# A change to a kernel

A Trainium2 kernel in raw Bass. Each change is traced through the code before it is run; then its result is given, and at the end why.

## The inputs

From the reference program:

~~~python
kernel_name = 'mk_audio_tower_d1_tok_audfeat512_r4_8bbcc0'
~~~

The reference program's inputs, by name, type and shape:

~~~text
x: float32 [8, 750, 128]
L0_tok_WQ: float32 [3, 128, 128]
L0_tok_WK: float32 [3, 128, 128]
L0_tok_WV: float32 [3, 128, 128]
L0_tok_BQ: float32 [128]
L0_tok_BK: float32 [128]
L0_tok_BV: float32 [128]
L0_attn_expand: float32 [128, 544]
L0_attn_project: float32 [256, 128]
L0_attn_position_bias_mult: float32 []
L0_ffn_router_w: float32 [64, 128]
L0_ffn_w1: float32 [512, 128]
L0_ffn_b1: float32 [512]
L0_ffn_w2: float32 [128, 512]
L0_ffn_b2: float32 [128]
~~~

## The kernel

This version passes the check below. Parts that the changes do not touch are left out, as marked.

~~~python
from contextlib import ExitStack
import concourse.bass as bass
from concourse import mybir
F32 = mybir.dt.float32
BF16 = mybir.dt.bfloat16
U32 = mybir.dt.uint32
ALU = mybir.AluOpType
ACT = mybir.ActivationFunctionType
AX = mybir.AxisListType
P = 128
B, LX = 8, 750
TAPS = 3
L = LX - TAPS + 1
NT = -(-L // P)
LP = NT * P
REST = L - (NT - 1) * P
XREST = LX - (NT - 1) * P
HALF = L // 2
NH, DH = 8, 16
GH = 4
NG = NH // GH
KS = 6 * DH
KM = KS + 2
STEPS = NG * 2 * NT
LAG = 16
RING = 12
def rows(t):
    return P if t < NT - 1 else REST
def token_attention(nc, ctx, hall, x, wq, wk, wv, bq, bk, bv):
    def sb(name, shape, dt):
        return ctx.enter_context(nc.sbuf_tensor(name, shape, dt))
    def psum(name, shape, dt):
        return ctx.enter_context(nc.psum_tensor(name, shape, dt))
    def sem(name):
        return ctx.enter_context(nc.semaphore(name))
    w_sb = {n: sb("w_" + n, [P, TAPS, P], F32) for n in "qkv"}
    b_col = {n: sb("b_" + n, [P, 1], F32) for n in "qk"}
    bv_row = sb("bv_row", [P, P], F32)
    ident = sb("ident", [P, P], F32)
    ident_bf = sb("ident_bf", [P, P], BF16)
    x_in = sb("x_in", [P, NT, P], F32)
    xT = sb("xT", [P, 2, LX + 2], F32)
    elu_exp = sb("elu_exp", [P, 2, HALF], F32)
    elu_neg = sb("elu_neg", [P, 2, HALF], F32)
    elu_out = sb("elu_out", [P, 2, HALF], F32)
    resid = sb("resid", [P, 2, HALF], F32)
    parts = {n: sb("parts_" + n, [P, 3, LP], BF16) for n in "qk"}
    q_rep = sb("q_rep", [KM, 2, NH, LP], BF16)
    k_rep = sb("k_rep", [KM, 2, NH, LP], BF16)
    v_z = sb("v_z", [P, 4 * P], F32)
    v_exp = sb("v_exp", [P, 4 * P], F32)
    v_neg = sb("v_neg", [P, 4 * P], F32)
    v_hat = sb("v_hat", [P, 2, NT * NH, 32], F32)
    probs = sb("probs", [P, RING, HALF], F32)
    out_T = sb("out_T", [P, NG, LP], F32)
    inv_sum = sb("inv_sum", [P, 2, 4 * GH], F32)
    neg_max = sb("neg_max", [P, NH * NT], F32)
    max_parts = sb("max_parts", [P, P], BF16)
    max_T = sb("max_T", [2 * GH * NT, P], BF16)
    ps_max = psum("ps_max", [P, 2, 2, 512], F32)
    ps_st = psum("ps_st", [P, 2, 512], F32)
    ps_pv = psum("ps_pv", [P, 512], F32)
    ps_misc = psum("ps_misc", [P, 512], F32)
    scratch = {n: nc.dram_tensor("scratch_" + n, (3, DH, NH, LP), BF16, kind="Internal").ap() for n in "qk"}
    loaded = sem("a_loaded")
    ident_set = sem("a_ident_set")
    ones_set = sem("a_ones_set")
    padded = sem("a_padded")
    x_loaded = sem("a_x_loaded")
    x_turned = sem("a_x_turned")
    xT_ready = sem("a_xT_ready")
    qk_full = sem("a_qk_full")
    qk_exp = sem("a_qk_exp")
    qk_neg = sem("a_qk_neg")
    qk_elu = sem("a_qk_elu")
    part_1 = sem("a_part_1")
    qk_resid = sem("a_qk_resid")
    part_2 = sem("a_part_2")
    qk_split = sem("a_qk_split")
    ident_steps = sem("a_ident_steps")
    scr_done = sem("a_scr_done")
    rep_done = [sem(f"a_rep_done{g}") for g in range(NG)]
    sc_full = sem("b_sc_full")
    sc_max = sem("b_sc_max")
    mx_hi = sem("b_mx_hi")
    mx_split = sem("b_mx_split")
    mx_turned = sem("b_mx_turned")
    mx_copied = sem("b_mx_copied")
    mx_rows = [sem(f"b_mx_rows{g}") for g in range(NG)]
    v_full = sem("b_v_full")
    v_biased = sem("b_v_biased")
    v_exped = sem("b_v_exped")
    v_negd = sem("b_v_negd")
    v_ready = sem("b_v_ready")
    st_full = sem("c_st_full")
    p_ready = sem("c_p_ready")
    pv_done = sem("c_pv_done")
    pv_copied = sem("c_pv_copied")
    o_turned = sem("c_o_turned")
    o_inv = sem("c_o_inv")
    o_done = sem("c_o_done")
    block = ctx.enter_context(nc.Block())
    PADDED = 7
    LOOP0, LOOPS = 1, 3
    def run(eng, body):
        for it in (-1, 0):
            body(it, it % 2, (True, it >= 0, False))
        with eng.Fori(0, LOOPS) as r:
            for u in range(2):
                body(r * 2 + (LOOP0 + u), (LOOP0 + u) % 2, (True, True, True))
        for it in (B - 1, B):
            body(it, it % 2, (False, it < B, True))
    def probs_step(it, s, stages):
        _, b, b1 = stages
        if s < LAG:
            return (it - 1, s + STEPS - LAG) if b1 else None
        return (it, s - LAG) if b and s < STEPS else None
    def first_of(it):
        return isinstance(it, int) and it < 0
    def misc(it, task):
        return ps_max[:, task % 4 // 2, task % 2, :] if first_of(it) else ps_misc
    def wait_apart(eng, sem, value):
        if not isinstance(value, int):
            value = eng.to_reg(value)
            eng.wait_ge(loaded, 16 * 6)
        eng.wait_ge(sem, value)
    @block.sync
    def _(sp):
        sp.dma_start(x_in[:, 0:NT - 1, :], x[0, 0:(NT - 1) * P, :].rearrange("(t p) c -> p t c", p=P)).then_inc(x_loaded, 16)
        sp.dma_start(x_in[0:XREST, NT - 1, :], x[0, (NT - 1) * P:LX, :]).then_inc(x_loaded, 16)
        for n, w in (("q", wq), ("k", wk), ("v", wv)):
            sp.dma_start(w_sb[n][:, :, :], w.rearrange("t i o -> i t o")).then_inc(loaded, 16)
        for n, b in (("q", bq), ("k", bk)):
            sp.dma_start(b_col[n][:, :], b.rearrange("(c o) -> c o", o=1)).then_inc(loaded, 16)
        sp.dma_start(bv_row[:, :], bass.AP(tensor=bv.tensor, offset=0, ap=[[0, P], [1, P]])).then_inc(loaded, 16)
        def replicate(odd, g):
            gs = slice(GH * g, GH * g + GH)
            for n, rep in (("q", q_rep), ("k", k_rep)):
                for r0, n_terms in ((0, 3), (3 * DH, 2), (5 * DH, 1)):
                    part = {0: 0, 3 * DH: 1, 5 * DH: 2}[r0] if n == "q" else 0
                    step = 0 if n == "q" else DH * NH * LP
                    src = bass.AP(tensor=scratch[n].tensor, offset=part * DH * NH * LP + GH * g * LP,
                                  ap=[[step, n_terms], [NH * LP, DH], [1, GH * LP]])
                    sp.dma_start(rep[r0:r0 + n_terms * DH, odd, gs, :], src).then_inc(rep_done[g], 16)
        def maxima_rows(it, odd, g):
            wait_apart(sp, mx_copied, it * NG + g + 1)
            for j in range(2):
                sp.dma_start(q_rep[KS + j:KS + j + 1, odd, GH * g:GH * g + GH, :],
                             max_T[j * GH * NT:(j + 1) * GH * NT, :]).then_inc(mx_rows[g], 16)
        def body(it, odd, stages):
            a, b, b1 = stages
            nxt = 1 - odd
            if a and not (isinstance(it, int) and it < 0):
                wait_apart(sp, x_turned, (it + 1) * 2)
                sp.dma_start(x_in[:, 0:NT - 1, :],
                             x[bass.ds(it + 1, 1), 0:(NT - 1) * P, :].rearrange("b (t p) c -> p (b t) c", p=P)).then_inc(x_loaded, 16)
                sp.dma_start(x_in[0:XREST, NT - 1, :],
                             x[bass.ds(it + 1, 1), (NT - 1) * P:LX, :].rearrange("b p c -> p (b c)")).then_inc(x_loaded, 16)
            if b:
                if b1:
                    wait_apart(sp, o_done, it * 4)
                replicate(odd, 1)
            if b1:
                maxima_rows(it - 1, nxt, 1)
            if a:
                wait_apart(sp, qk_split, (it + 1) * 4 + 4)
                if not isinstance(it, int) or it >= 0:
                    wait_apart(sp, rep_done[1], (it + 1) * 96)
                else:
                    sp.wait_ge(padded, PADDED)
                for n in "qk":
                    for j in range(3):
                        sp.dma_start(scratch[n][j].rearrange("d h l -> h d l"), parts[n][:, j, :]).then_inc(scr_done, 16)
                if b:
                    maxima_rows(it, odd, 0)
                wait_apart(sp, scr_done, (it + 1) * 96 + 96)
                if b1:
                    wait_apart(sp, p_ready, (it - 1) * 96 + 48)
                replicate(nxt, 0)
            elif b:
                maxima_rows(it, odd, 0)
        run(sp, body)
    @block.gpsimd
    def _(pool):
        pool.memset(ident[:, :], 0.0).then_inc(ident_steps, 1)
        pool.wait_ge(ident_steps, 1)
        pool.affine_select(out=ident[:, :], in_=ident[:, :], compare_op=ALU.not_equal, fill=1.0, base=0,
                           pattern=[[-1, P]], channel_multiplier=1).then_inc(ident_steps, 1)
        pool.wait_ge(ident_steps, 2)
        pool.tensor_copy(ident_bf[:, :], ident[:, :]).then_inc(ident_set, 1)
        pool.wait_ge(ident_set, 1)
        def body(it, odd, stages):
            a, b, b1 = stages
            if a:
                for i in range(4):
                    n, hh = "qk"[i // 2], i % 2
                    cols = slice(HALF * hh, HALF * hh + HALF)
                    k = (it + 1) * 4 + i + 1
                    wait_apart(pool, part_1, k)
                    pool.tensor_tensor(resid[:, i % 2, :], elu_out[:, i % 2, :], parts[n][:, 0, cols], ALU.subtract).then_inc(qk_resid, 1)
                    wait_apart(pool, part_2, k)
                    pool.tensor_tensor(parts[n][:, 2, cols], resid[:, i % 2, :], parts[n][:, 1, cols], ALU.subtract).then_inc(qk_split, 1)
                for r, nt in ((0, 4), (1, 2)):
                    wait_apart(pool, v_exped, (it + 1) * 2 + r + 1)
                    if r or not first_of(it):
                        wait_apart(pool, v_ready, (it + 1) * 2 + r)
                    pool.tensor_scalar(v_neg[:, 0:nt * P], v_exp[:, 0:nt * P], 1.0, -1.0, ALU.min, ALU.add).then_inc(v_negd, 1)
            if first_of(it):
                pool.wait_ge(v_negd, 2)
                pool.memset(k_rep[KS:KM, :, :, :], 1.0).then_inc(ones_set, 1)
                pool.wait_ge(ones_set, 1)
        run(pool, body)
    @block.scalar
    def _(act):
        act.wait_ge(loaded, 16 * 6)
        def body(it, odd, stages):
            a, b, b1 = stages
            nxt = 1 - odd
            def before(s):
                if a and s in (2, 3):
                    r = s - 2
                    lo, hi = (0, 4 * P) if r == 0 else (4 * P, LX)
                    act.wait_ge(x_turned, (it + 1) * 2 + r + 1)
                    act.copy(xT[:, nxt, lo:hi], misc(it, r)[:, 0:hi - lo]).then_inc(xT_ready, 1)
                if a and s in (4, 6, 8, 10):
                    i = (s - 4) // 2
                    act.wait_ge(qk_full, (it + 1) * 4 + i + 1)
                    if i >= 2 or not first_of(it):
                        act.wait_ge(qk_neg, (it + 1) * 4 + i - 1)
                    act.activation(elu_exp[:, i % 2, :], misc(it, 2 + i)[:, 0:HALF], ACT.Exp,
                                   bias=b_col["qk"[i // 2]][:, 0:1]).then_inc(qk_exp, 1)
                if a and s in (6, 8, 10, 12):
                    i = (s - 6) // 2
                    act.wait_ge(qk_elu, (it + 1) * 4 + i + 1)
                    if not first_of(it) and i % 2 == 0:
                        act.wait_ge(scr_done, (it + 1) * 96)
                    act.copy(parts["qk"[i // 2]][:, 0, HALF * (i % 2):HALF * (i % 2) + HALF], elu_out[:, i % 2, :]).then_inc(part_1, 1)
                if a and s in (7, 9, 11, 13):
                    i = (s - 7) // 2
                    act.wait_ge(qk_resid, (it + 1) * 4 + i + 1)
                    act.copy(parts["qk"[i // 2]][:, 1, HALF * (i % 2):HALF * (i % 2) + HALF], resid[:, i % 2, :]).then_inc(part_2, 1)
                first_half = (s - LAG + STEPS - 8) % STEPS
                if first_half % 6 == 0 and (b1 if s < LAG + 8 else b):
                    i, cb = first_half // 6, it - 1 if s < LAG + 8 else it
                    act.wait_ge(pv_done, cb * STEPS + 6 * i + 6)
                    act.copy(out_T[:, i // 2, HALF * (i % 2):HALF * (i % 2) + HALF], ps_pv[:, 0:HALF]).then_inc(pv_copied, 1)
                if (b and s == 13) or (b1 and s == 1):
                    g, mb = (0, it) if s == 13 else (1, it - 1)
                    act.wait_ge(mx_turned, mb * NG + g + 1)
                    if g:
                        act.wait_ge(mx_rows[0], mb * 32 + 32)
                    elif b1:
                        act.wait_ge(mx_rows[1], (mb - 1) * 32 + 32)
                    act.copy(max_T[:, :], ps_misc[0:2 * GH * NT, 0:P // 2].bitcast(BF16)).then_inc(mx_copied, 1)
                if a and s in (18, 22):
                    r, nt = ((0, 4), (1, 2))[(s - 18) // 4]
                    act.wait_ge(v_biased, (it + 1) * 2 + r + 1)
                    if r or not first_of(it):
                        act.wait_ge(v_negd, (it + 1) * 2 + r)
                    act.activation(v_exp[:, 0:nt * P], v_z[:, 0:nt * P], ACT.Exp).then_inc(v_exped, 1)
            for s in range(STEPS):
                before(s)
                if (c := probs_step(it, s, stages)):
                    cb, cs = c
                    kt = cs % NT
                    for j in range(GH):
                        n = GH * cs + j
                        act.wait_ge(st_full, cb * 96 + n + 1)
                        if j == 0 and not (isinstance(cb, int) and cb == 0 and cs < 3):
                            act.wait_ge(pv_done, cb * STEPS + cs - 2)
                        act.activation(probs[0:rows(kt), n % RING, :], ps_st[0:rows(kt), n % 2, 0:HALF], ACT.Exp,
                                       scale=DH ** -0.5).then_inc(p_ready, 1)
        run(act, body)
    @block.vector
    def _(dve):
        for n in "qk":
            dve.memset(parts[n][:, :, L:LP], 0.0).then_inc(padded, 1)
        dve.memset(out_T[:, :, L:LP], 1.0).then_inc(padded, 1)
        dve.memset(neg_max[:, :], 0.0).then_inc(padded, 1)
        dve.memset(max_parts[:, :], 0.0).then_inc(padded, 1)
        dve.memset(inv_sum[:, :, :], 1.0).then_inc(o_done, 4)
        dve.memset(v_hat[:, :, :, DH:32], 0.0).then_inc(padded, 1)
        dve.wait_ge(padded, PADDED - 1)
        dve.memset(v_hat[:, :, :, DH:DH + 1], 1.0).then_inc(padded, 1)
        dve.wait_ge(loaded, 16 * 6)
        def body(it, odd, stages):
            a, b, b1 = stages
            nxt = 1 - odd
            def outputs(i, r):
                nt, k = ((4, 2)[r], 2 * i + r)
                dve.wait_ge(o_turned, (it - 1) * 4 + k + 1)
                o = ps_misc[:, 0:nt * P].rearrange("p (n d) -> p n d", d=32)
                dve.reciprocal(inv_sum[:, r, 0:nt * GH], o[:, :, DH]).then_inc(o_inv, 1)
                dve.wait_ge(o_inv, (it - 1) * 4 + k + 1)
                h = hall[:, bass.ds((it - 1) * LP + 4 * r * P, nt * P)].rearrange("p (t c) -> p t c", c=P)
                dve.tensor_tensor(h[:, :, GH * DH * i:GH * DH * (i + 1)].rearrange("p t (n d) -> p t n d", d=DH),
                                  o[:, :, 0:DH].rearrange("p (t n) d -> p t n d", t=nt),
                                  inv_sum[:, r, 0:nt * GH].rearrange("p (t n) -> p t n", t=nt).unsqueeze(3).broadcast_to([P, nt, GH, DH]),
                                  ALU.mult).then_inc(o_done, 1)
            def maxima(mb, g):
                w = GH * NT
                dve.wait_ge(sc_max, mb * 48 + 24 * g + 24)
                if not (isinstance(mb, int) and mb == 0 and g == 0):
                    dve.wait_ge(mx_turned, mb * NG + g)
                dve.tensor_copy(max_parts[:, 0:w], neg_max[:, w * g:w * g + w]).then_inc(mx_hi, 1)
                dve.wait_ge(mx_hi, mb * NG + g + 1)
                dve.tensor_tensor(max_parts[:, w:2 * w], neg_max[:, w * g:w * g + w], max_parts[:, 0:w], ALU.subtract).then_inc(mx_split, 1)
            def before(s):
                if a and s in (5, 7, 9, 11):
                    i = (s - 5) // 2
                    dve.wait_ge(qk_exp, (it + 1) * 4 + i + 1)
                    dve.tensor_scalar(elu_neg[:, i % 2, :], elu_exp[:, i % 2, :], 1.0, -1.0, ALU.min, ALU.add).then_inc(qk_neg, 1)
                    dve.wait_ge(qk_neg, (it + 1) * 4 + i + 1)
                    if i >= 2 or not first_of(it):
                        dve.wait_ge(qk_split, (it + 1) * 4 + i - 1)
                    dve.scalar_tensor_tensor(elu_out[:, i % 2, :], misc(it, 2 + i)[:, 0:HALF], b_col["qk"[i // 2]][:, 0:1],
                                             elu_neg[:, i % 2, :], ALU.add, ALU.max).then_inc(qk_elu, 1)
                if b and s == 12:
                    maxima(it, 0)
                if b1 and s == 0:
                    maxima(it - 1, 1)
                if b1 and s in (15, 16):
                    outputs(0, s - 15)
                if b1 and s in (LAG + 3, LAG + 4):
                    outputs(1, s - LAG - 3)
                if a and s in (19, 23):
                    r, nt = ((0, 4), (1, 2))[(s - 19) // 4]
                    dve.wait_ge(v_negd, (it + 1) * 2 + r + 1)
                    if b1 and r == 0:
                        dve.wait_ge(pv_done, it * STEPS)
                    dve.tensor_tensor(v_hat[:, nxt, 4 * r * NH:(4 * r + nt) * NH, 0:DH],
                                      v_z[:, 0:nt * P].rearrange("p (n d) -> p n d", d=DH),
                                      v_neg[:, 0:nt * P].rearrange("p (n d) -> p n d", d=DH), ALU.max).then_inc(v_ready, 1)
                if a and s in (17, 21):
                    r, nt = ((0, 4), (1, 2))[(s - 17) // 4]
                    dve.wait_ge(v_full, (it + 1) * 2 + r + 1)
                    if r or not first_of(it):
                        dve.wait_ge(v_ready, (it + 1) * 2 + r)
                    dve.tensor_tensor(v_z[:, 0:nt * P].rearrange("p (n d) -> p n d", d=P),
                                      misc(it, 6 + r)[:, 0:nt * P].rearrange("p (n d) -> p n d", d=P),
                                      bv_row[:, :].unsqueeze(1).broadcast_to([P, nt, P]), ALU.add).then_inc(v_biased, 1)
            for s in range(STEPS):
                before(s)
                if b:
                    for n in (2 * s, 2 * s + 1):
                        g, t, j = n // 24, n % 24 // GH, n % GH
                        col = (g * GH + j) * NT + t
                        dve.wait_ge(sc_full, it * 48 + n + 1)
                        dve.tensor_reduce(neg_max[0:rows(t), col:col + 1], ps_max[0:rows(t), n % 2, :, 0:HALF],
                                          AX.XY, ALU.max, negate=True).then_inc(sc_max, 1)
        run(dve, body)
    @block.tensor
    def _(pe):
        pe.wait_ge(ident_set, 1)
        def body(it, odd, stages):
            a, b, b1 = stages
            nxt = 1 - odd
            tenants = {}
            if not first_of(it):
                tenants[0] = (v_biased, it * 2 + 2) if a or b else (o_done, it * 4)
            def take(task, reader, value):
                k = task % 4 if first_of(it) else 0
                if k in tenants:
                    pe.wait_ge(*tenants[k])
                tenants[k] = (reader, value)
                return misc(it, task)
            def constants():
                pe.wait_ge(padded, PADDED)
                pe.wait_ge(ones_set, 1)
            def scores_T(cb, cs, j):
                g, qh, kt = cs // 12, cs % 12 // NT, cs % NT
                n, h = GH * cs + j, GH * g + j
                slot = odd if cb is it else nxt
                if not (isinstance(cb, int) and cb == 0 and n < 2):
                    pe.wait_ge(p_ready, cb * 96 + n - 1)
                if cs % 12 == 0 and j == 0:
                    pe.wait_ge(mx_rows[g], cb * 32 + 32)
                pe.matmul(ps_st[0:rows(kt), n % 2, 0:HALF], k_rep[0:KM, slot, h, kt * P:kt * P + rows(kt)],
                          q_rep[0:KM, slot, h, qh * HALF:qh * HALF + HALF], start=True, stop=True).then_inc(st_full, 1)
            def scores(n):
                g, t, j = n // 24, n % 24 // GH, n % GH
                h = GH * g + j
                if n >= 2 or not isinstance(it, int) or it > 0:
                    pe.wait_ge(sc_max, it * 48 + n - 1)
                if n % 24 == 0:
                    pe.wait_ge(rep_done[g], it * 96 + 96)
                for hh in range(2):
                    last = pe.matmul(ps_max[0:rows(t), n % 2, hh, 0:HALF], q_rep[0:KS, odd, h, t * P:t * P + rows(t)],
                                     k_rep[0:KS, odd, h, hh * HALF:hh * HALF + HALF], start=True, stop=True)
                last.then_inc(sc_full, 1)
            def apply(cb, s):
                g, kt = s // 12, s % NT
                slot = odd if cb is it else nxt
                pe.wait_ge(p_ready, cb * 96 + 4 * s + 4)
                if s == 0:
                    pe.wait_ge(v_ready, cb * 2 + 2)
                if kt == 0 and not (isinstance(cb, int) and cb == 0 and s == 0):
                    pe.wait_ge(pv_copied, cb * 4 + s // NT)
                for j in range(GH):
                    n = GH * s + j
                    last = pe.matmul(ps_pv[32 * j:32 * j + 32, 0:HALF], v_hat[0:rows(kt), slot, kt * NH + GH * g + j, :],
                                     probs[0:rows(kt), n % RING, :], start=(kt == 0), stop=(kt == NT - 1),
                                     tile_position=(0, 32 * j))
                last.then_inc(pv_done, 1)
            def turn_outputs(g, r):
                nt = (4, 2)[r]
                bank = take(0, o_done, it * 4 + 2 * g + r + 1)
                pe.wait_ge(pv_copied, (it - 1) * 4 + 2 * g + 2)
                for t in range(nt):
                    last = pe.transpose(bank[:, t * P:(t + 1) * P], out_T[:, g, (4 * r + t) * P:(4 * r + t + 1) * P], ident[:, :])
                last.then_inc(o_turned, 1)
            def turn_maxima(mb, g):
                bank = take(0, mx_copied, mb * NG + g + 1)
                pe.wait_ge(mx_split, mb * NG + g + 1)
                pe.transpose(bank[:, 0:P // 2].bitcast(BF16), max_parts[:, :], ident_bf[:, :]).then_inc(mx_turned, 1)
            def after(s):
                if b1 and s == 0:
                    turn_maxima(it - 1, 1)
                if a and s in (1, 2):
                    bank = take(s - 1, xT_ready, (it + 1) * 2 + s)
                    if s == 1:
                        pe.wait_ge(x_loaded, (it + 1) * 32 + 32)
                    for t in ((0, 1, 2, 3), (4, 5))[s - 1]:
                        n = P if t < NT - 1 else XREST
                        last = pe.transpose(bank[:, (t % 4) * P:(t % 4) * P + n], x_in[0:n, t, :], ident[0:n, 0:n])
                    last.then_inc(x_turned, 1)
                if a and s in (3, 5, 7, 9):
                    i = (s - 3) // 2
                    bank = take(2 + i, qk_elu, (it + 1) * 4 + i + 1)
                    if i == 0:
                        if first_of(it):
                            pe.wait_ge(loaded, 16 * 6)
                        pe.wait_ge(xT_ready, (it + 1) * 2 + 2)
                    for tap in range(TAPS):
                        lo = tap + HALF * (i % 2)
                        last = pe.matmul(bank[:, 0:HALF], w_sb["qk"[i // 2]][:, tap, :], xT[:, nxt, lo:lo + HALF],
                                         start=(tap == 0), stop=(tap == TAPS - 1))
                    last.then_inc(qk_full, 1)
                if b and s == 12:
                    turn_maxima(it, 0)
                if b1 and s in (14, 15):
                    turn_outputs(0, s - 14)
                if b1 and s in (LAG + 2, LAG + 3):
                    turn_outputs(1, s - LAG - 2)
                if a and s in (16, 20):
                    r, nt = ((0, 4), (1, 2))[(s - 16) // 4]
                    bank = take(6 + r, v_biased, (it + 1) * 2 + r + 1)
                    for t in range(4 * r, 4 * r + nt):
                        for tap in range(TAPS):
                            last = pe.matmul(bank[0:rows(t), (t % 4) * P:(t % 4 + 1) * P], xT[:, nxt, tap + t * P:tap + t * P + rows(t)],
                                             w_sb["v"][:, tap, :], start=(tap == 0), stop=(tap == TAPS - 1))
                    last.then_inc(v_full, 1)
            if b and not b1:
                constants()
            for s in range(STEPS):
                c = probs_step(it, s, stages)
                if c:
                    scores_T(*c, 0)
                if b:
                    scores(2 * s)
                if c:
                    scores_T(*c, 1)
                if LAG <= s < LAG + 2:
                    if b1:
                        apply(it - 1, s - LAG + STEPS - 2)
                elif c:
                    apply(c[0], c[1] - 2)
                if c:
# ... lines 469 to 475 left out
QK = 16
E2 = 256
NE, CAP = 64, 128
FFN = 512
NF = FFN // P
EPS = 1e-5
NEG = -1e30
PLACES = ([("scores", i) for i in range(NT)] + [("turn3", 0), ("logits", 0)] + [("ffn1", 0), ("ffn1", 1)]
# ... lines 484 to 486 left out
SLOT = {place: n % 4 for n, place in enumerate(PLACES)}
def gated_units(nc, ctx, hall, expand, project, pos_mult, router_T, w1_T, b1, w2_T, b2, out):
    def sb(name, shape, dt):
        return ctx.enter_context(nc.sbuf_tensor(name, shape, dt))
    def sem(name):
        return ctx.enter_context(nc.semaphore(name))
# ... lines 493 to 510 left out
    bias_fac = sb("bias_fac", [P, L], F32)
    take_out = sb("take_out", [KS, 2, 2], F32)
    half_neg = sb("half_neg", [P, NT], F32)
    mv2 = sb("mv2", [P, NT, 2], F32)
# ... lines 515 to 519 left out
    nx2T = sb("nx2T", [P, LP], F32)
    part_a = sb("part_a", [KS, L], BF16)
    left_a = sb("left_a", [KS, L], F32)
    part_b = sb("part_b", [KS, L], BF16)
    qk_rep = sb("qk_rep", [KM, 2, LP], BF16)
    gel = sb("gel", [P, 4, P], F32)
    vals = sb("vals", [P, NT, P + 1], F32)
# ... lines 527 to 562 left out
    slots = ctx.enter_context(nc.psum_tensor("slots", [P, 4, 1024], F32))
# ... lines 564 to 567 left out
    N_SETUP = 35
    S = {n: sem("g_" + n) for n in (
# ... lines 570 to 577 left out
    def run(eng, body):
        body(-1, (True, False, False))
        body(0, (True, True, False))
        body(1, (True, True, True))
        with eng.Fori(2, B - 1) as r:
            body(r, (True, True, True))
        body(B - 1, (False, True, True))
        body(B, (False, False, True))
    def wait_apart(eng, sem, value):
        if not isinstance(value, int):
            value = eng.to_reg(value)
            eng.wait_ge(loaded, 16 * 8)
        eng.wait_ge(sem, value)
    def first(it, at):
        return isinstance(it, int) and it <= at
    @block.sync
    def _(sp):
        for dst, src in ((expand_sb[:, :], expand), (project_sb[:, :, :], project.rearrange("(a p) n -> p a n", a=2)),
                         (router_sb[:, :], router_T), (w1_sb[:, :], w1_T), (w2_sb[:, :, :], w2_T.rearrange("(f p) n -> p f n", f=NF)),
                         (b1_col[:, :], b1), (b2_row[:, :], bass.AP(tensor=b2.tensor, offset=0, ap=[[0, P], [1, P]])),
                         (mult_col[:, :], bass.AP(tensor=pos_mult.tensor, offset=0, ap=[[0, P], [1, 1]]))):
            sp.dma_start(dst, src).then_inc(loaded, 16)
        def body(it, stages):
            _, y, z = stages
            if y:
                wait_apart(sp, S["y_maxT"], it + 1)
                for j in range(2):
                    sp.dma_start(qk_rep[KS + j:KS + j + 1, 0, :], nmax_T[j * NT:(j + 1) * NT, :]).then_inc(S["y_rows"], 16)
            if z:
                wait_apart(sp, S["z_out"], it)
                sp.dma_start(out[bass.ds(it - 1, 1), 0:(NT - 1) * P, :].rearrange("b (t p) c -> p (b t) c", p=P),
                             y_out[:, 0:NT - 1, :]).then_inc(S["z_stored"], 16)
                sp.dma_start(out[bass.ds(it - 1, 1), (NT - 1) * P:L, :].rearrange("b p c -> p (b c)"),
                             y_out[0:REST, NT - 1, :]).then_inc(S["z_stored"], 16)
        run(sp, body)
        sp.wait_ge(S["z_stored"], 32 * B)
    @block.gpsimd
    def _(pool):
        count = [0]
        def step(ins):
            count[0] += 1
            ins.then_inc(setup, 1)
            pool.wait_ge(setup, count[0])
        def select(t, op, fill, base, per_partition, per_column):
            step(pool.affine_select(out=t, in_=t, compare_op=op, fill=fill, base=base,
                                    pattern=[[per_column, t.shape[-1]]], channel_multiplier=per_partition))
# ... lines 624 to 644 left out
        step(pool.memset(nmax_parts[:, :], 0.0))
        step(pool.memset(qk_rep[KS:KM, 1, :], 1.0))
        pool.wait_ge(loaded, 16 * 8)
        step(pool.tensor_scalar(mult_col[:, :], mult_col[:, :], -1.0, None, ALU.mult))
# ... lines 649 to 656 left out
        def chain(sem, per, n, k, ins):
            ins.then_inc(sem, 1)
            wait_apart(pool, sem, n * per + k + 1)
        def body(it, stages):
            x, y, z = stages
            if z:
                n = it - 1
# ... lines 664 to 737 left out
    def _(act):
# ... lines 739 to 742 left out
        act.wait_ge(loaded, 16 * 8)
        def body(it, stages):
            x, y, z = stages
            if z:
                n = it - 1
                act.wait_ge(S["z_turned"], n + 1)
                if not first(it, 1):
                    act.wait_ge(S["z_f1"], n * NF)
                act.copy(nx3T[:, :], slots[:, SLOT["turn3", 0], 0:LP]).then_inc(S["z_nx3T"], 1)
                for f in range(NF):
                    act.wait_ge(S["z_f1"], n * NF + f + 1)
# ... lines 754 to 758 left out
                    if y and f == 1:
                        maxima(it)
            elif y:
                maxima(it)
            if y:
# ... lines 764 to 776 left out
            if x:
                n = it + 1
                act.wait_ge(S["x_turned"], n + 1)
                act.copy(nx2T[:, :], slots[:, SLOT["turn2", 0], 0:LP]).then_inc(S["x_nx2T"], 1)
            if y:
                act.wait_ge(S["y_turned"], it + 1)
                act.copy(attT[:, :], slots[:, SLOT["turn_att", 0], 0:LP]).then_inc(S["y_attT"], 1)
            if x:
                n = it + 1
                for j in range(2):
                    act.wait_ge(S["x_qk"], n * 2 + j + 1)
                    if n_prev(it, j):
                        act.wait_ge(S["x_rep"], n * 2 + j)
                    act.copy(part_a[:, :].rearrange("p (a l) -> p a l", a=2),
                             slots[0:KS, SLOT["qk", j], :].rearrange("p (a l) -> p a l", a=2)[:, :, 0:HALF]).then_inc(S["x_part_a"], 1)
                    act.wait_ge(S["x_left"], n * 2 + j + 1)
                    act.copy(part_b[:, :], left_a[:, :]).then_inc(S["x_part_b"], 1)
                for j, (t0, nt) in enumerate(((0, 4), (4, 2))):
                    act.wait_ge(S["x_val"], n * 2 + j + 1)
# ... lines 796 to 804 left out
        def n_prev(it, j):
            return j or not first(it, -1)
        def maxima(it):
            act.wait_ge(S["y_turned_max"], it + 1)
            if not first(it, 0):
                act.wait_ge(S["y_rows"], it * 32)
            act.copy(nmax_T[:, :], slots[0:2 * NT, SLOT["turn_max", 0], 0:P // 2].bitcast(BF16)).then_inc(S["y_maxT"], 1)
        run(act, body)
    @block.vector
    def _(dve):
# ... lines 815 to 821 left out
        dve.wait_ge(setup, N_SETUP)
        def body(it, stages):
            x, y, z = stages
            if z:
                n = it - 1
# ... lines 827 to 841 left out
            def maxima(t):
                dve.wait_ge(S["y_sc"], it * NT + t + 1)
                dve.tensor_reduce(nmax[0:rows(t), t:t + 1], slots[0:rows(t), SLOT["scores", t], 0:min(P * (t + 1), L)],
                                  AX.X, ALU.max, negate=True).then_inc(S["y_max"], 1)
# ... lines 846 to 927 left out
            def split(j):
                n = it + 1
                z_ps = slots[0:KS, SLOT["qk", j], :].rearrange("p (a l) -> p a l", a=2)[:, :, 0:HALF]
                dve.wait_ge(S["x_part_a"], n * 2 + j + 1)
                dve.scalar_tensor_tensor(left_a[:, :].rearrange("p (a l) -> p a l", a=2), part_a[:, :].rearrange("p (a l) -> p a l", a=2),
                                         take_out[:, j, 0:1], z_ps, ALU.mult, ALU.add).then_inc(S["x_left"], 1)
                dve.wait_ge(S["x_part_b"], n * 2 + j + 1)
                dve.scalar_tensor_tensor(qk_rep[0:KS, j, 0:L], part_b[:, :], take_out[:, j, 1:2], left_a[:, :],
                                         ALU.mult, ALU.add).then_inc(S["x_rep"], 1)
            if x:
# ... lines 938 to 958 left out
    def _(pe):
# ... lines 960 to 962 left out
        tenants = {}
        def body(it, stages):
            x, y, z = stages
            if not first(it, 0) and not (isinstance(it, int) and it > B - 1):
                for place, reader, value in ((("values", 0), "x_vals", it * 2 + 1), (("values", 1), "x_vals", it * 2 + 2),
                                             (("local", 0), "x_localT", it * 2 + 1), (("local", 1), "x_localT", it * 2 + 2)):
                    tenants[SLOT[place]] = (S[reader], value)
            def take(name, i, reader, value):
                k = SLOT[name, i]
                if k in tenants:
                    pe.wait_ge(*tenants[k])
                tenants[k] = (S[reader], value)
                return slots[:, k, :]
            def pieces(lo, hi):
                return [(a, min(b, hi)) for a, b in ((lo, 512), (512, 1024)) if a < min(b, hi)] if lo < 512 else [(lo, hi)]
            def turn(slot, src):
                for t in range(NT):
                    last = pe.transpose(slot[:, t * P:(t + 1) * P], src[:, t, :], ident[:, :])
                return last
            def ffn1(f):
                n = it - 1
                o = take("ffn1", f, "z_hid", n * NF + f + 1)
                for h in range(2):
                    last = pe.matmul(o[:, 512 * h:512 * h + HALF], w1_sb[:, f * P:(f + 1) * P], nx3T[:, h * HALF:(h + 1) * HALF],
                                     start=True, stop=True)
                last.then_inc(S["z_f1"], 1)
            if y:
                for t in range(NT):
# ... lines 991 to 994 left out
                    for a, b in pieces(0, w):
                        diag = b == w
                        last = pe.matmul(o[0:rows(t), a:b], qk_rep[0:KS, 0, t * P:t * P + rows(t)], qk_rep[0:KS, 1, a:b],
                                         start=True, stop=not diag)
                        if diag:
# ... lines 1000 to 1021 left out
            if y:
                for k in range(NT):
# ... lines 1024 to 1027 left out
                    for a, b in pieces(0, w):
                        diag = a == 0
                        last = pe.matmul(o[0:rows(k), a:b], qk_rep[0:KM, 1, k * P:k * P + rows(k)], qk_rep[0:KM, 0, k * P + a:k * P + b],
                                         start=True, stop=not diag)
                        if diag:
# ... lines 1033 to 1035 left out
            if z:
# ... lines 1037 to 1039 left out
                for t in range(NT):
                    for u in range(t + 1):
                        last = pe.matmul(o[:, t * NE:(t + 1) * NE], (before_bf if u == t else ones_bf)[0:rows(u), :],
                                         chosen[0:rows(u), u, :], start=(u == 0), stop=(u == t))
                for u in range(NT):
# ... lines 1045 to 1073 left out
            if x:
                for j in range(2):
# ... lines 1076 to 1078 left out
                    for h in range(2):
                        last = pe.matmul(o[0:KS, 512 * h:512 * h + HALF], qk_w[:, j, :, :].rearrange("p a c -> p (a c)"),
                                         nx2T[:, h * HALF:(h + 1) * HALF], start=True, stop=True)
                    last.then_inc(S["x_qk"], 1)
# ... lines 1083 to 1108 left out
def build(nc, x, wq, wk, wv, bq, bk, bv, expand, project, pos_mult, router_T, w1_T, b1, w2_T, b2, out):
    with ExitStack() as whole:
        hall = whole.enter_context(nc.sbuf_tensor("hall", [P, B * LP], F32))
        with ExitStack() as ctx:
            token_attention(nc, ctx, hall, x, wq, wk, wv, bq, bk, bv)
        with ExitStack() as ctx:
            gated_units(nc, ctx, hall, expand, project, pos_mult, router_T, w1_T, b1, w2_T, b2, out)
def kernel(**inputs):
    import numpy as np
    import concourse.bacc as bacc
    from concourse.bass_utils import run_bass_kernel_spmd
    def plain(name):
        return np.ascontiguousarray(inputs[name])
    nc = bacc.Bacc("TRN2", target_bir_lowering=False, num_devices=1)
    arrays = {
# ... lines 1124 to 1129 left out
        "w1_T": np.ascontiguousarray(plain("L0_ffn_w1").T),
        "b1": np.ascontiguousarray(plain("L0_ffn_b1").reshape(NF, P).T),
        "w2_T": np.ascontiguousarray(plain("L0_ffn_w2").T),
        "b2": plain("L0_ffn_b2"),
    }
    arrays = {"in_" + n: a for n, a in arrays.items()}
    args = [nc.dram_tensor(n, a.shape, mybir.dt.from_np(a.dtype), kind="ExternalInput").ap() for n, a in arrays.items()]
    args.append(nc.dram_tensor("out_h", (B, L, P), F32, kind="ExternalOutput").ap())
    build(nc, *args)
    return run_bass_kernel_spmd(nc, [arrays], core_ids=[0]).results[0]["out_h"]
~~~

## The check

Each version is built for the chip and then run in the instruction-level simulator with its race detector on. The run must end, and the outputs must be finite and agree with the reference within bounds. A version can fail by a data race, a semaphore race, a deadlock, NaN or inf, wrong values, a read of memory that it has not written, or a refusal by the build. The simulator fills memory that was never written with NaN and refuses most reads of bytes that still belong to an earlier tile. The race detector takes semaphore waits and drains, with what follows from them, as order. Queue order serves between TensorE's matmuls and transposes, except in the row-tile case below; on another engine it does not order a compute instruction's write after an earlier compute instruction's read, whatever the distance. It also counts as data races, when nothing orders them, two engines on one PSUM bank and 32-partition quadrant, reads included; two matmuls from different row tiles of one tiling mode into one bank and quadrant; and two Pool instructions in which different Q7 cores both read or both write the same 16 partitions, the cores being counted from each operand's start partition. A wait on an engine's compute instruction covers its earlier compute instructions. Most reads of SBUF or PSUM bytes last written under another tensor's name are refused, padding included.

## Change 1, to the kernel above

~~~diff
--- before.py
+++ after.py
@@ -162,6 +162,8 @@
                 replicate(odd, 1)
             if b1:
                 maxima_rows(it - 1, nxt, 1)
+            if b:
+                maxima_rows(it, odd, 0)
             if a:
                 wait_apart(sp, qk_split, (it + 1) * 4 + 4)
                 if not isinstance(it, int) or it >= 0:
@@ -171,14 +173,10 @@
                 for n in "qk":
                     for j in range(3):
                         sp.dma_start(scratch[n][j].rearrange("d h l -> h d l"), parts[n][:, j, :]).then_inc(scr_done, 16)
-                if b:
-                    maxima_rows(it, odd, 0)
                 wait_apart(sp, scr_done, (it + 1) * 96 + 96)
                 if b1:
                     wait_apart(sp, p_ready, (it - 1) * 96 + 48)
                 replicate(nxt, 0)
-            elif b:
-                maxima_rows(it, odd, 0)
         run(sp, body)
     @block.gpsimd
     def _(pool):
@@ -200,15 +198,15 @@
                     pool.tensor_tensor(resid[:, i % 2, :], elu_out[:, i % 2, :], parts[n][:, 0, cols], ALU.subtract).then_inc(qk_resid, 1)
                     wait_apart(pool, part_2, k)
                     pool.tensor_tensor(parts[n][:, 2, cols], resid[:, i % 2, :], parts[n][:, 1, cols], ALU.subtract).then_inc(qk_split, 1)
+                if first_of(it):
+                    pool.wait_ge(qk_split, 4)
+                    pool.memset(k_rep[KS:KM, :, :, :], 1.0).then_inc(ones_set, 1)
+                    pool.wait_ge(ones_set, 1)
                 for r, nt in ((0, 4), (1, 2)):
                     wait_apart(pool, v_exped, (it + 1) * 2 + r + 1)
                     if r or not first_of(it):
                         wait_apart(pool, v_ready, (it + 1) * 2 + r)
                     pool.tensor_scalar(v_neg[:, 0:nt * P], v_exp[:, 0:nt * P], 1.0, -1.0, ALU.min, ALU.add).then_inc(v_negd, 1)
-            if first_of(it):
-                pool.wait_ge(v_negd, 2)
-                pool.memset(k_rep[KS:KM, :, :, :], 1.0).then_inc(ones_set, 1)
-                pool.wait_ge(ones_set, 1)
         run(pool, body)
     @block.scalar
     def _(act):
@@ -239,11 +237,6 @@
                     i = (s - 7) // 2
                     act.wait_ge(qk_resid, (it + 1) * 4 + i + 1)
                     act.copy(parts["qk"[i // 2]][:, 1, HALF * (i % 2):HALF * (i % 2) + HALF], resid[:, i % 2, :]).then_inc(part_2, 1)
-                first_half = (s - LAG + STEPS - 8) % STEPS
-                if first_half % 6 == 0 and (b1 if s < LAG + 8 else b):
-                    i, cb = first_half // 6, it - 1 if s < LAG + 8 else it
-                    act.wait_ge(pv_done, cb * STEPS + 6 * i + 6)
-                    act.copy(out_T[:, i // 2, HALF * (i % 2):HALF * (i % 2) + HALF], ps_pv[:, 0:HALF]).then_inc(pv_copied, 1)
                 if (b and s == 13) or (b1 and s == 1):
                     g, mb = (0, it) if s == 13 else (1, it - 1)
                     act.wait_ge(mx_turned, mb * NG + g + 1)
@@ -258,13 +251,28 @@
                     if r or not first_of(it):
                         act.wait_ge(v_negd, (it + 1) * 2 + r)
                     act.activation(v_exp[:, 0:nt * P], v_z[:, 0:nt * P], ACT.Exp).then_inc(v_exped, 1)
+            def copy_outputs(s):
+                cs = (s - LAG) % STEPS
+                if cs % NT == 1 and (b1 if s <= LAG + 1 else b):
+                    cb, i = (it - 1, cs // NT - 1) if s < LAG else (it, cs // NT - 1)
+                    if i < 0:
+                        cb, i = cb - 1, NG * 2 - 1
+                    if isinstance(cb, int) and cb < 0:
+                        return
+                    act.wait_ge(pv_done, cb * STEPS + NT * i + NT)
+                    act.copy(out_T[:, i // 2, HALF * (i % 2):HALF * (i % 2) + HALF], ps_pv[:, 0:HALF]).then_inc(pv_copied, 1)
             for s in range(STEPS):
                 before(s)
-                if (c := probs_step(it, s, stages)):
+                c = probs_step(it, s, stages)
+                if not c:
+                    copy_outputs(s)
+                if c:
                     cb, cs = c
                     kt = cs % NT
                     for j in range(GH):
                         n = GH * cs + j
+                        if j == GH - 1:
+                            copy_outputs(s)
                         act.wait_ge(st_full, cb * 96 + n + 1)
                         if j == 0 and not (isinstance(cb, int) and cb == 0 and cs < 3):
                             act.wait_ge(pv_done, cb * STEPS + cs - 2)
~~~

### Trace

1. The hunks, in order.
 - Sync: `maxima_rows(it, odd, 0)` now runs under `if b:` ahead of the `qk_split` wait; both later calls go. Touches `q_rep` rows 96–97, `max_T`, `mx_copied`, `mx_rows[0]`.
 - Pool: the `k_rep[KS:KM]` memset moves before the `v_neg` loop, waiting on `qk_split >= 4` rather than `v_negd >= 2`.
 - Scalar, first part: the `ps_pv` to `out_T` copy leaves `before(s)`. Touches `pv_done`, `pv_copied`.
 - Scalar, second part: `copy_outputs(s)` is called before the last of the four exps of a step, or at once where the step has no exps.

2. Sync, trip counts. For `it = -1`, b is false and no row DMA is issued. For 0 to 6, and for 7 (a false, b true), the call comes from the same `if b`. Body 8 has b false. That is eight calls for g=0, each adding 32 to `mx_rows[0]`, so `pe.wait_ge(mx_rows[g], cb * 32 + 32)` still gets its count.

3. Sync, deadlock. Does the earlier wait hold back something that its own producer needs? `mx_copied >= it*2+1` comes from the act copy at s=13, behind `turn_maxima(it, 0)` at PE s=12. That needs `mx_split`, hence scores 0–23, hence `rep_done[0]` from the previous body. PE at s=12 also needs `rep_done[1]`, issued by `replicate(odd, 1)` above the new call. The act copy waits `mx_rows[1]` for batch it-1, issued just above as well. The scratch DMAs now pushed behind it wait for `qk_split >= (it+1)*4+4`, whose last `part_2` is also made at act s=13, and act's own `scr_done` waits are `(it+1)*96`, the previous body's total. Nothing up to s=13 needs this body's scratch stores, so the queue moves.

4. Sync, overwriting. The DMA writes `q_rep[96:98, odd, 0:4]`, last read by `scores_T` of batch it-2. Those matmuls ended by s=15 of body it-1 on PE, before the transpose behind `mx_turned`, so the chain `mx_turned`, act copy, `mx_copied` covers them. `max_T` is not rewritten until `act.wait_ge(mx_rows[0], mb * 32 + 32)` at s=1 of the next body. The full 32 means both DMAs landed, as the Trainium skill's DMA page asks. This hunk is ordered.

5. Pool. The memset starts at partition 96, so its core counting differs from that of the 128-partition instructions around it; consecutive Pool instructions are no barrier between Q7 cores, according to the Trainium skill's GPSIMD page. Before it, `pool.wait_ge(qk_split, 4)`: in body -1 the loop makes exactly four increments, and the fourth is Pool's latest instruction, so all earlier ones are covered. After it, `pool.wait_ge(ones_set, 1)` stands before the first `v_neg` instruction. Could the wait block? The four increments are Pool's own, already issued. The v path waits for `v_exped`, later at act s=18, which does not depend on `ones_set`. PE's `constants()` asks `ones_set` only in body 0. The DMAs into `k_rep` write rows 0–95, disjoint. Both sides are fenced.

6. Scalar, which copy happens when. Old: the expression reduces to s, so copies i=0..3 of batch it-1 came at s=0, 6, 12, 18. New: `cs = (s - 16) % 24`, `cs % 6 == 1` at s=5 (13), 11 (19), 17 (1), 23 (7).
 - s=5: cb=it-1, i=1, under b1.
 - s=11: cb=it-1, i=2, under b1.
 - s=17: i=-1, corrected to cb=it-1, i=3, under b1.
 - s=23: cb=it, i=0, under b.
 
 Body 0 makes only (0,0). Bodies 1–7 make i=1,2,3 of it-1 and then i=0 of it. Body 8 makes (7,1), (7,2), and (7,3); at s=17 `probs_step` gives None there, and `if not c` makes the call. Order per batch is 0,1,2,3, in all 32. With body -1 both flags are false. In the loop cb is an expression, `it` or `it - 1`, and the `isinstance` return does not fire.

7. Scalar, deadlock. The copy waits for an apply that PE issues in the same step: at s=23, `pv_done >= it*24+6` comes from `apply(it, 5)`, called as `apply(c[0], c[1] - 2)` with c[1]=7. Does PE, to get there, need act's fourth exp of this step? Before apply, PE runs `scores_T` j=0 and 1, which wait `p_ready` at n-1, i.e. up to the previous step's last exp for j=1. Apply 5 waits `p_ready` 24, two steps old. `scores(2*s)` waits `sc_max` of DVE step s-1, whose inputs come from PE's earlier scores; what DVE needs from act up to there comes from earlier act steps. At s=17, `apply(it-1, 23)` waits `p_ready` (it-1)*96+96, act s=15. So PE reaches the apply with no help from act's held exp.

8. The other direction: act's third exp, j=2, needs PE's `scores_T` j=2, which lies in or around lines 469–475, left out. Its wait is `p_ready` cb*96+n-1, satisfied by exp j=0, ahead of the copy. `scores_T` j=3 wants exp j=1, also ahead. No printed PE wait in that step wants the copy.

9. PE's users of `pv_copied`. `apply(it, 6)` at s=0 of the next body waits it*4+1, delivered at act s=23. `apply(it, 0)` at s=18 waits it*4, i.e. the copy at act s=17. `apply` 12 and 18 at s=6 and 12 want counts 2 and 3, made at s=5 and 11. `turn_outputs(0, r)` after s=14 wants (it-1)*4+2; `turn_outputs(1, r)` after s=18 wants +4, made at s=17. Each copy comes one act step before its consumer.

10. Races on `ps_pv` and `out_T`. The next accumulation's first apply waits for `pv_copied`, so PE does not write the bank while act reads it. `out_T[:, 0]` for batch it is now written in body it at s=23, earlier than before. Are the transposes of batch it-1 (s=14, 15) finished? They precede `apply(it, 5)` on PE's queue, and act waits on that apply's `pv_done`; a wait covers PE's earlier instructions. For i=2 (s=11 of body it+1), the readers were at s=18, 19 of body it, also before. The memset of columns L:LP is disjoint from 0:748.

11. Probs ring: the j=0 wait `pv_done >= cb*24+cs-2` is unchanged, and the delayed fourth exp writes a slot that this wait already freed. The copies' operands are unchanged, so legality and space do not move.

12. Weighing: no fault followed from the printed lines. The riskiest new access is the copy into `out_T[:, 0]` at s=23, closed by `act.wait_ge(pv_done, cb * STEPS + NT * i + NT)`; the interlock with PE in one step is closed by the `p_ready` offset of two. The left-out PE lines carry a small remaining doubt. The forecast is that the version will pass.

Verdict before the run: it passes the check (chance of passing: 92 in 100).

### Result

The version failed with a data race.

~~~text
PsumBankConflict: PSUM bank conflict (core 0): PE WRITE(ps_max) and the earlier DVE READ(ps_max) both use PSUM bank 2, partitions 0-31, and nothing orders them: the earlier instruction is DVE instruction #17 and engine PE is only synchronized with DVE instructions through #16.
Prior Instruction I-2110 : DVE TensorTensor wait:S[b_v_full]>=1 out=[dt.float32@v_z_set:[[512, 128], [1, 512]]] in=[dt.float32@ps_max_set+1024:[[2048, 128], [1, 512]], dt.float32@bv_row_set:[[128, 128], [0, 4], [1, 128]]] op=AluOpType.add  update:S[b_v_biased]++1
Current Instruction I-3083 :  PE Matmult out=[dt.float32@ps_max_set+1024:[[2048, 128], [1, 374]]] in=[dt.bfloat16@k_rep_set+768:[[12288, 96], [1, 374]], dt.bfloat16@q_rep_set+768:[[12288, 96], [1, 128]]] start_tensor_calc=True stop_tensor_calc=True tile_size=(128, 128) tile_position=(0, 0) 
~~~

## Trying a fix

PE's matmul of `scores(1)` in body 0 writes bank 2 (`ps_max[:, 1, 0]`, offset 1024) with no order after DVE #17. DVE #17 reads the same bank in body -1 as `misc(-1, 6)`, since 6 % 4 = 2, and makes `v_biased` 1. Formerly `ones_set` followed `v_negd >= 2`, hence `v_exped` 2 and `v_biased` 2, so `constants()` carried that order. The moved Pool memset follows only `qk_split >= 4`; that still covers tasks 4 and 5 in banks 0 and 1, but not tasks 6 and 7 in banks 2 and 3. `take(0, ...)` in body 0 waits for `v_biased` 2 too late. PE needs `v_biased >= 2` before `scores(1)`. One wait in `constants()` covers both banks, its `hh` = 1 matmul included, and keeps the early memset.

~~~diff
--- before.py
+++ after.py
@@ -376,4 +376,5 @@
                 pe.wait_ge(padded, PADDED)
                 pe.wait_ge(ones_set, 1)
+                pe.wait_ge(v_biased, 2)
             def scores_T(cb, cs, j):
                 g, qh, kt = cs // 12, cs % 12 // NT, cs % NT
~~~

Count 2 puts both DVE reads of tasks 6 and 7 before every score matmul. PE issued both `v_full` increments in body -1, and DVE, act and Pool finish that chain without body 0, so no deadlock follows. The third `v_biased` increment needs a `v_full` that PE issues after this wait, so no semaphore race arises. The remaining risk is a second fault in the moved copies or row DMAs; their printed orders hold, so a pass is likely. Chance of passing: 93 in 100.

The patched version passed the check.

The pass confirms that no fault the check finds remains; it was not run on a chip. The patch cures the fault and keeps the early memset. It holds `scores(0)` too, which writes only banks 0 and 1 and does not need this wait. A wait inside `scores` at n = 1 of body 0 would be the narrower place. No run separated bank 3 from bank 2.

## Why change 1 failed

The Trainium skill's PSUM page gives the rule: two engines on one bank and quadrant need an order. In `scores` nothing else supplied it: `sc_max` is skipped for n below 2 in body 0, and `rep_done[0]` descends only from `qk_split` and the `padded` memsets. On a chip an overlap raises `PSUM_COLLISION`, and a matmul that runs first destroys the sums.

The trace in hindsight. Step 5 went wrong. Step 1 had noted "waiting on `qk_split >= 4` rather than `v_negd >= 2`", but step 5 tested only blocking, Pool's neighbours and the rows of `k_rep`, and ended "Both sides are fenced." It even named `constants()` as the consumer of `ones_set`, without asking what the old increment told PE beyond the memset.

The printed `misc` shows tasks 6 and 7 in `ps_max[:, 1, :]`, and `scores` shows no `take`. Task 7 was exposed too: its DVE read waits `v_ready` 1, which needs the first `v_neg`, now queued behind the memset. Step 12 ranked the `out_T` copy riskiest and inherited the omission; the copy order in step 6 and the interlock in step 7 hold.

To carry over. When a change weakens the wait before a semaphore increment, list what every waiter on that semaphore learned through the old wait, including reads of PSUM banks lent to another task at the prologue's hand-over, and find another order for each that a waiter still relies on.
